# A change to a kernel

A Trainium2 kernel in Tile for eight cores. Each change is traced through the code before it is run; then its result is given, and at the end why.

## The inputs

From the reference program:

~~~python
kernel_name = 'mk_metaformer_d1_conv_nhwc512_r2_6e2c9d'
~~~

The reference program's inputs, by name, type and shape, before any split over the cores:

~~~text
x: bfloat16 [8, 48, 48, 256]
L0_conv_W_in: bfloat16 [256, 1024]
L0_conv_conv_k: bfloat16 [3, 3, 1, 512]
L0_conv_W_xproj: bfloat16 [512, 40]
L0_conv_W_dt: bfloat16 [8, 512]
L0_conv_b_dt: bfloat16 [512]
L0_conv_A_log: bfloat16 [16]
L0_conv_Dskip: bfloat16 [512]
L0_conv_W_dtN: bfloat16 [512, 16]
L0_conv_b_dtN: bfloat16 [16]
L0_conv_ln_g: bfloat16 [512]
L0_conv_ln_b: bfloat16 [512]
L0_conv_W_out: bfloat16 [512, 256]
L0_conv_b_out: bfloat16 [256]
~~~

## The kernel

This version passes the check below.

~~~python
import concourse.bass as bass
import concourse.tile as tile
from concourse import mybir
AF = mybir.ActivationFunctionType
ALU = mybir.AluOpType
BF = mybir.dt.bfloat16
F32 = mybir.dt.float32
I32 = mybir.dt.int32
L = 2304
ORDERED = {
    mybir.EngineType.Activation, mybir.EngineType.DVE, mybir.EngineType.PE, mybir.EngineType.Pool,
}
NKB = 9
D = 512
NST = 16
G = 2
NG = NST // G
def input_shard_spec():
    return {"x": (("core_a", "core_b", "hbm"), None, None, None)}
def kernel(tc: tile.TileContext, ins: dict, outs: list) -> None:
    nc = tc.nc
    P = "L0_conv_"
    x = ins["x"]
    out = outs[0]
    x_flat = x[:, :, :, :].rearrange("o h w c -> (o h w) c")
    out_flat = out[:, :, :, :].rearrange("b h w c -> b (h w) c")
    from contextlib import ExitStack
    with tc.manual_schedule(engines=ORDERED), ExitStack() as es:
        cst = es.enter_context(tc.sbuf_pool(name="cst", bufs=1))
        wk = es.enter_context(tc.sbuf_pool(name="wk", bufs=2))
        sm = es.enter_context(tc.sbuf_pool(name="sm", bufs=3))
        ps_b = es.enter_context(tc.psum_pool(name="ps_b", bufs=2))
        ps_h = es.enter_context(tc.psum_pool(name="ps_h", bufs=2))
        ps_y = es.enter_context(tc.psum_pool(name="ps_y", bufs=1))
        ps_m = es.enter_context(tc.psum_pool(name="ps_m", bufs=2))
        def x_tile(b, tag):
            t = wk.tile([128, 2, 256], BF, name=tag)
            nc.sync.dma_start(
                out=t[:],
                in_=x_flat[256 * b : 256 * b + 256, :].rearrange("(k two) c -> k two c", two=2),
            )
            return t
        x_head = wk.tile([128, 2, 512], BF, name="x_head", bufs=1)
        x_tail = wk.tile([128, 8, 512], BF, name="every", bufs=1)
        def xin(b):
            return (x_head[:, b] if b < 2 else x_tail[:, b - 2]).rearrange("p (two c) -> p two c", two=2)
        def load_x(b0, b1):
            nc.sync.dma_start(
                out=x_head[:] if b0 == 0 else x_tail[:, b0 - 2 : b1 - 2],
                in_=x_flat[256 * b0 : 256 * b1, :].rearrange("(b k two) c -> k b (two c)", k=128, two=2),
            )
        load_x(0, 2)
        W_in = cst.tile([128, 2, 1024], BF, name="W_in")
        win_v = ins[P + "W_in"][:, :].rearrange("(k p) n -> p k n", p=128)
        nc.scalar.dma_start(out=W_in[:, :, 0:512], in_=win_v[:, :, 0:512])
        nc.scalar.preload_act_table_set("natural_log_exp_and_others")
        krow = cst.tile([10, D], BF, name="krow")
        nc.sync.dma_start(out=krow[0:9, :], in_=ins[P + "conv_k"][:, :, :, :].rearrange("a b o d -> (a b o) d"))
        nc.sync.dma_start(out=krow[9:10, :], in_=ins[P + "Dskip"][:].rearrange("(o d) -> o d", o=1))
        alog = cst.tile([1, NST], BF, name="alog")
        nc.sync.dma_start(out=alog[:], in_=ins[P + "A_log"][:].rearrange("(o d) -> o d", o=1))
        load_x(2, 4)
        W_xr = cst.tile([128, 4, 40], BF, name="W_xr")
        nc.sync.dma_start(out=W_xr[:], in_=ins[P + "W_xproj"][:, :].rearrange("(k p) n -> p k n", p=128))
        W_dt = cst.tile([8, D], BF, name="W_dt")
        nc.sync.dma_start(out=W_dt[:], in_=ins[P + "W_dt"][:, :])
        lrow = cst.tile([3, D], BF, name="lrow")
        for i, nm in enumerate(("ln_g", "ln_b", "b_dt")):
            nc.sync.dma_start(out=lrow[i : i + 1, :], in_=ins[P + nm][:].rearrange("(o d) -> o d", o=1))
        W_nr = cst.tile([128, 4, 16], BF, name="W_nr")
        nc.sync.dma_start(out=W_nr[:], in_=ins[P + "W_dtN"][:, :].rearrange("(k p) n -> p k n", p=128))
        bdtN_bf = cst.tile([48, 1], BF, name="bdtN_bf")
        nc.sync.dma_start(out=bdtN_bf[32:48, :], in_=ins[P + "b_dtN"][:].rearrange("(d o) -> d o", o=1))
        load_x(4, 9)
        nc.sync.dma_start(out=W_in[:, :, 512:1024], in_=win_v[:, :, 512:1024])
        W_out = cst.tile([128, 4, 256], BF, name="W_out")
        nc.sync.dma_start(out=W_out[:], in_=ins[P + "W_out"][:, :].rearrange("(k p) n -> p k n", p=128))
        bout_row = cst.tile([1, 256], BF, name="bout_row")
        nc.sync.dma_start(out=bout_row[:], in_=ins[P + "b_out"][:].rearrange("(o d) -> o d", o=1))
        ident = cst.tile([128, 128], BF, name="ident")
        nc.gpsimd.memset(ident[:], 1.0)
        nc.gpsimd.affine_select(
            out=ident[:], in_=ident[:], pattern=[[-1, 128]], compare_op=ALU.is_equal, fill=0.0,
            base=0, channel_multiplier=1,
        )
        ones = cst.tile([1, 128], BF, name="ones")
        nc.gpsimd.memset(ones[:], 1.0)
        W_xp = cst.tile([128, 4, 80], BF, name="W_xp")
        nc.gpsimd.memset(W_xp[:], 0.0)
        W_dtN = cst.tile([128, 4, 48], BF, name="W_dtN")
        nc.gpsimd.memset(W_dtN[:], 0.0)
        xlnT = cst.tile([128, 2, L], BF, name="xlnT")
        xh = cst.tile([128, 4, 50, 50], BF, name="xh")
        nc.gpsimd.memset(xh[:, :, 0, :], 0.0)
        nc.gpsimd.memset(xh[:, :, 49, :], 0.0)
        nc.gpsimd.memset(xh[:, :, 1:49, 0], 0.0)
        nc.gpsimd.memset(xh[:, :, 1:49, 49], 0.0)
        xc = cst.tile([128, 4, L + 2], BF, name="xc")
        nc.gpsimd.memset(xc[:, :, 0:2], 0.0)
        dt = cst.tile([128, 4, L + 2], BF, name="dt")
        nc.gpsimd.memset(dt[:, :, 0:2], 0.0)
        xpT = cst.tile([80, L + 2], BF, name="xpT")
        nc.gpsimd.memset(xpT[:, 0:2], 0.0)
        h_last = cst.tile([128, NG, 4 * G], BF, name="h_last")
        def tok(t, off, b, j):
            a = 256 * b + (0 if j < 0 else 2)
            v = t[:, off, a : a + 256] if off is not None else t[:, a : a + 256]
            v = v.rearrange("p (k two) -> p k two", two=2)
            return v[:, :, 1 if j < 0 else j]
        def stats(src, name):
            st = sm.tile([128, 2, 6], F32, name=name + "_s")
            mv = sm.tile([128, 2, 2], F32, name=name + "_v")
            for p in range(2):
                nc.vector.bn_stats(st[:, p], src[p])
                nc.vector.bn_aggr(mv[:, p], st[:, p])
            return mv
        l1 = {}
        def ln1_stats(bs):
            n = len(bs)
            st = sm.tile([128, n, 2, 6], F32, name=f"l1_s{n}", bufs=2)
            mv = sm.tile([128, n, 2, 2], F32, name=f"l1_v{n}", bufs=2)
            r = sm.tile([128, n, 2], F32, name=f"l1_r{n}", bufs=2)
            m = sm.tile([128, n, 2], F32, name=f"l1_m{n}", bufs=2)
            for i, b in enumerate(bs):
                for j in range(2):
                    nc.vector.bn_stats(st[:, i, j], xin(b)[:, j])
                l1[b] = (r[:, i], m[:, i])
            for i, b in enumerate(bs):
                for j in range(2):
                    nc.vector.bn_aggr(mv[:, i, j], st[:, i, j])
            nc.vector.tensor_scalar(out=r[:], in0=mv[:, :, :, 1], scalar1=1e-6, scalar2=None, op0=ALU.add)
            nc.scalar.activation(r[:], r[:], AF.Ln)
            nc.scalar.activation(r[:], r[:], AF.Exp, scale=-0.5)
            def finish():
                nc.vector.scalar_tensor_tensor(
                    out=m[:], in0=mv[:, :, :, 0], scalar=-1.0, in1=r[:], op0=ALU.mult, op1=ALU.mult
                )
                for b in bs:
                    ln1_apply(b)
            return finish
        head = [True]
        banks = [0]
        def bank():
            banks[0] += 1
            if head[0] and banks[0] % 2:
                return ps_y.tile([128, D], F32, name=("ye", "yo")[banks[0] // 2 % 2])
            return ps_m.tile([128, D], F32, name="mm")
        def ln1_apply(b):
            r, m = l1[b]
            for p in range(2):
                nc.vector.tensor_scalar(
                    out=xin(b)[:, p], in0=xin(b)[:, p], scalar1=r[:, p : p + 1], scalar2=m[:, p : p + 1],
                    op0=ALU.mult, op1=ALU.add,
                )
        def ln1_pe(b):
            tp = ps_m.tile([128, 2, 2, 128], BF, name="mm")
            for kc in range(2):
                for p in range(2):
                    nc.tensor.transpose(tp[:, kc, p, :], xin(b)[:, p, kc * 128 : (kc + 1) * 128], ident[:])
            return tp
        def copy_on(e):
            return nc.scalar.copy if e == "A" else nc.vector.tensor_copy
        def ln1_ev(b, tp, e):
            dst = xlnT[:, :, 256 * b : 256 * b + 256].rearrange("c kc (k two) -> c kc two k", two=2)
            if e == "AV":
                nc.scalar.copy(dst[:, 0], tp[:, 0])
                nc.vector.tensor_copy(dst[:, 1], tp[:, 1])
            else:
                copy_on(e)(dst, tp[:])
        xh_rows = [(0, 7), (7, 17), (17, 25), (25, 33), (33, 41), (41, 48)]
        xc_rows = [(0, 6), (6, 16), (16, 24), (24, 32), (32, 40), (40, 48)]
        def win_pe(g, db):
            r0, r1 = xh_rows[g]
            n = (r1 - r0) * 48
            pt = bank()
            for kc in range(2):
                nc.tensor.matmul(
                    pt[:, 0:n], lhsT=W_in[:, kc, db * 128 : (db + 1) * 128],
                    rhs=xlnT[:, kc, r0 * 48 : r1 * 48], start=(kc == 0), stop=(kc == 1),
                )
            return pt
        def win_ev(g, db, pt, e):
            r0, r1 = xh_rows[g]
            n = (r1 - r0) * 48
            copy_on(e)(xh[:, db, r0 + 1 : r1 + 1, 1:49], pt[:, 0:n].rearrange("p (r c) -> p r c", c=48))
        def conv_pe(g, db):
            r0, r1 = xc_rows[g]
            pt = bank()[:, 0 : 48 * (r1 - r0)].rearrange("p (r c) -> p r c", c=48)
            for tap in range(9):
                dy, dx = tap // 3, tap % 3
                nc.tensor.matmul(
                    pt[:], lhsT=kd[:, db, tap, :],
                    rhs=xh[:, db, r0 + dy : r1 + dy, dx : dx + 48], start=(tap == 0), stop=(tap == 8),
                )
            return pt
        def tsl(g):
            return slice(48 * xc_rows[g][0] + 2, 48 * xc_rows[g][1] + 2)
        def tn(g):
            return 48 * (xc_rows[g][1] - xc_rows[g][0])
        def conv_ev(g, db, pt, e):
            copy_on(e)(xc[:, db, tsl(g)].rearrange("p (r c) -> p r c", c=48), pt)
        def proj_pe(g):
            pt = bank()[0:80]
            for db in range(4):
                nc.tensor.matmul(
                    pt[:, 0 : tn(g)], lhsT=W_xp[:, db, :], rhs=xc[:, db, tsl(g)], start=(db == 0), stop=(db == 3)
                )
            return pt
        def proj_ev(g, pt):
            nc.vector.tensor_copy(xpT[:, tsl(g)], pt[:, 0 : tn(g)])
        def dts_pe(g, db):
            pt = bank()
            nc.tensor.matmul(
                pt[:, 0 : tn(g)], lhsT=W_dt[:, db * 128 : (db + 1) * 128], rhs=xpT[0:8, tsl(g)], start=True, stop=True
            )
            return pt
        def dts_ev(g, db, pt):
            nc.scalar.activation(dt[:, db, tsl(g)], pt[:, 0 : tn(g)], AF.Softplus, bias=bdt_col[:, db : db + 1])
        def dbs_pe(g):
            pt = bank()[0:48]
            for db in range(4):
                nc.tensor.matmul(pt[:, 0 : tn(g)], lhsT=W_dtN[:, db, :], rhs=dt[:, db, tsl(g)], start=(db == 0), stop=(db == 3))
            return pt
        def dbs_ev(g, pt):
            nc.vector.scalar_tensor_tensor(
                out=xpT[32:48, tsl(g)], in0=pt[32:48, 0 : tn(g)], scalar=bdtN_col[32:48], in1=xpT[32:48, tsl(g)],
                op0=ALU.add, op1=ALU.mult,
            )
        szT = {}
        def zs_pe(b, half):
            pt = ps_m.tile([128, 2, 256], F32, name="mm")
            for dd in range(2):
                c0 = 512 + (half * 2 + dd) * 128
                for kc in range(2):
                    nc.tensor.matmul(
                        pt[:, dd], lhsT=W_in[:, kc, c0 : c0 + 128], rhs=xlnT[:, kc, 256 * b : 256 * b + 256],
                        start=(kc == 0), stop=(kc == 1),
                    )
            return pt
        def zs_ev(b, half, pt):
            if half == 0:
                szT[b] = wk.tile([128, 4, 256], BF, name="sz", bufs=5)
            nc.scalar.activation(szT[b][:, half * 2 : half * 2 + 2], pt[:], AF.Silu)
        def exp_tables():
            nc.scalar.preload_act_table_set("natural_log_exp_and_others")
        xres, xrt = {}, {}
        def load_res(b):
            xrt[b] = x_tile(b, "x_res")
        def residual_pe(b, j):
            xr = xrt[b]
            pr = ps_m.tile([128, 256], F32, name="mm")
            szv = szT[b][:].rearrange("p a (k two) -> p a k two", two=2)
            for db in range(4):
                nc.tensor.matmul(pr[:], lhsT=szv[:, db, :, j], rhs=W_gb[:, 1, db, :], start=(db == 0), stop=False)
            nc.tensor.matmul(pr[:], lhsT=ident[:], rhs=xr[:, j], start=False, stop=False)
            nc.tensor.matmul(pr[:], lhsT=ones[:, 0:128], rhs=bout_row[:], start=False, stop=True)
            return pr
        def residual_ev(b, j, pr):
            if j == 0:
                xres[b] = wk.tile([128, 2, 256], F32, name="xres")
            nc.scalar.copy(xres[b][:, j], pr[:])
        prep = {}
        def pdt_pe(b):
            prep.setdefault(b, {})
            dtsum = wk.tile([128, 4, 128], F32, name="dtsum")
            a = 256 * b
            v0 = dt[:, :, a : a + 256].rearrange("p d (k two) -> p d k two", two=2)[:, :, :, 1]
            v1 = dt[:, :, a + 2 : a + 258].rearrange("p d (k two) -> p d k two", two=2)[:, :, :, 0]
            nc.gpsimd.tensor_tensor(out=dtsum[:], in0=v0, in1=v1, op=ALU.add)
            pa = ps_m.tile([128, 2, D], BF, name="mm")
            for j in range(2):
                for db in range(4):
                    nc.tensor.transpose(pa[:, j, db * 128 : (db + 1) * 128], tok(dt, db, b, j), ident[:])
            prep[b]["dtsum"] = dtsum
            return pa
        def pdt_ev(b, pa):
            dtT = wk.tile([128, 2, D], BF, name="dtT")
            nc.vector.tensor_copy(dtT[:], pa[:])
            prep[b]["dtT"] = dtT
        def px_pe(b):
            pa = ps_m.tile([128, 2, D], BF, name="mm")
            for i, j in ((0, 0), (1, -1)):
                for db in range(4):
                    nc.tensor.transpose(pa[:, i, db * 128 : (db + 1) * 128], tok(xc, db, b, j), ident[:])
            return pa
        def px_ev(b, pa):
            xT = wk.tile([128, 3, D], BF, name="xT")
            nc.vector.tensor_copy(xT[:, 0:2], pa[:])
            prep.setdefault(b, {})["xT"] = xT
        def pxo_pe(b):
            pb = ps_m.tile([128, D + 3 * 80], BF, name="mm")
            for i, j in ((0, 0), (1, -1), (2, 1)):
                nc.tensor.transpose(pb[:, D + 80 * i : D + 80 * i + 80], tok(xpT, None, b, j), ident[0:80, 0:80])
            for db in range(4):
                nc.tensor.transpose(pb[:, db * 128 : (db + 1) * 128], tok(xc, db, b, 1), ident[:])
            return pb
        def pxo_ev(b, pb):
            pcv = pb[:, D : D + 240].rearrange("p (i a w) -> p i a w", i=3, w=16)
            bc = wk.tile([128, 5, NST], BF, name="bc")
            nc.vector.tensor_copy(bc[:, 2:4], pcv[:, 0, 2:5:2])
            nc.vector.tensor_copy(bc[:, 4], pcv[:, 1, 2])
            nc.vector.tensor_copy(bc[:, 0:2], pcv[:, 2, 2:5:2])
            nc.vector.tensor_copy(prep[b]["xT"][:, 2], pb[:, 0:D])
            junk = sm.tile([128, NST], F32, name="junk")
            s_o = sm.tile([128, 1], F32, name="s_o")
            nc.vector.scalar_tensor_tensor(
                out=junk[:], in0=bc[:, 0], scalar=1.0, in1=bc[:, 1], op0=ALU.mult, op1=ALU.mult, accum_out=s_o[:],
            )
            sd = wk.tile([128, 128], BF, name="sd")
            nc.vector.tensor_scalar(out=sd[:], in0=ident[:], scalar1=s_o[:], scalar2=None, op0=ALU.mult)
            prep[b].update(bc=bc, sd=sd)
        grp = {}
        pys = {}
        CO, DBE, CE, DBP = range(4)
        def a_exps(s, i):
            b, g = divmod(s, NG)
            if i == 0:
                grp.setdefault(s, {})["wu"] = (wk.tile([128, G, 2, D], BF, name="wu", bufs=5))
            nc.scalar.activation(grp[s]["wu"][:, i], prep[b]["dtT"][:], AF.Exp, scale=a_regs[g * G + i])
        def a_decay(s, i):
            b, g = divmod(s, NG)
            if i == 0:
                grp[s]["a2"] = wk.tile([128, 4, G, 128], F32, name="a2", bufs=3)
            nc.scalar.activation(grp[s]["a2"][:, :, i, :], prep[b]["dtsum"][:], AF.Exp, scale=a_regs[g * G + i])
        def a_pool(s):
            b, g = divmod(s, NG)
            p = prep[b]
            n0 = g * G
            dg = wk.tile([128, 4, G, 128], BF, name="dg", bufs=5)
            nc.gpsimd.affine_select(
                out=dg[:], in_=p["bc"][:, 1:5, n0 : n0 + G].unsqueeze(3).to_broadcast([128, 4, G, 128]),
                pattern=[[0, 4], [0, G], [-1, 128]], compare_op=ALU.is_equal, fill=0.0, base=0, channel_multiplier=1,
            )
            grp.setdefault(s, {})["dg"] = dg
        def a_w(s, i):
            b, g = divmod(s, NG)
            wu = grp[s]["wu"]
            (nc.gpsimd if s else nc.vector).tensor_tensor(out=wu[:, i, 0], in0=wu[:, i, 0], in1=prep[b]["xT"][:, 1, :], op=ALU.mult)
        def carry_pool(s):
            b, g = divmod(s, NG)
            a2 = grp[s]["a2"]
            if b:
                carry = sm.tile([128, 4, G], BF, name="carry")
                nc.gpsimd.tensor_tensor(
                    out=carry[:], in0=a2[:, :, :, 0], in1=h_last[:, g].rearrange("p (a n) -> p a n", a=4), op=ALU.mult
                )
                grp[s]["carry"] = carry
            nc.gpsimd.memset(a2[:, :, :, 0], 0.0)
        def b2_pe(s, half):
            b, g = divmod(s, NG)
            q = grp[s]
            xT, dg, wu = prep[b]["xT"], q["dg"], q["wu"]
            pb = ps_b.tile([128, 2, G, 128], F32, name="b2")
            for dd in range(2):
                db = half * 2 + dd
                ds = slice(db * 128, (db + 1) * 128)
                nc.tensor.matmul(
                    pb[:, dd].rearrange("p n k -> p (n k)"), lhsT=xT[:, 0, ds],
                    rhs=dg[:, DBE].rearrange("p n k -> p (n k)"), start=(dd == 0), stop=False, skip_group_check=True,
                )
                for i in range(G):
                    nc.tensor.matmul(
                        pb[:, dd, i, :], lhsT=wu[:, i, 0, ds], rhs=dg[:, DBP, i, :], start=False,
                        stop=(not b and dd == 1 and i == G - 1), skip_group_check=True,
                    )
            if b:
                nc.tensor.matmul(
                    pb[:, :, :, 0], lhsT=ident[:], rhs=q["carry"][:, half * 2 : half * 2 + 2, :],
                    start=False, stop=True, skip_group_check=True,
                )
            q["b2", half] = pb
        def scan(s, half):
            q = grp[s]
            if half == 0:
                q["h"] = wk.tile([128, 4, G, 128], BF, name="h", bufs=2)
            nc.vector.tensor_tensor_scan(
                q["h"][:, half * 2 : half * 2 + 2].rearrange("p a n k -> p (a n k)"),
                q["a2"][:, half * 2 : half * 2 + 2].rearrange("p a n k -> p (a n k)"),
                q["b2", half][:].rearrange("p a n k -> p (a n k)"), 0.0, ALU.mult, ALU.add,
            )
        def h_keep(s):
            b, g = divmod(s, NG)
            if b + 1 < NKB:
                nc.gpsimd.tensor_copy(h_last[:, g].rearrange("p (a n) -> p a n", a=4), grp[s]["h"][:, :, :, 127])
        def h_pe(s, half):
            q = grp[s]
            if half == 0:
                q["ph"] = ps_h.tile([128, G, D], BF, name="hT")
            for i in range(G):
                for db in (2 * half, 2 * half + 1):
                    nc.tensor.transpose(q["ph"][:, i, db * 128 : (db + 1) * 128], q["h"][:, db, i, :], ident[:])
        def h_ev(s, e):
            q = grp[s]
            q["hT"] = wk.tile([128, G, D], BF, name="hTs", bufs=3)
            copy_on(e)(q["hT"][:], q["ph"][:])
        def u_mul(s):
            q = grp[s]
            uv = q["wu"][:, :, 1, :]
            nc.vector.tensor_tensor(out=uv, in0=uv, in1=q["hT"][:], op=ALU.mult)
        def y_pe(s):
            b, g = divmod(s, NG)
            q = grp.pop(s)
            if g == 0:
                pys[b] = [ps_y.tile([128, D], F32, name="ye"), ps_y.tile([128, D], F32, name="yo")]
            py = pys[b]
            dg, hT, wu = q["dg"], q["hT"], q["wu"]
            for i in range(G):
                nc.tensor.matmul(py[0][:], lhsT=dg[:, CE, i, :], rhs=hT[:, i, :], start=(g == 0 and i == 0), stop=False, skip_group_check=True)
            if g == 0:
                nc.tensor.matmul(py[1][:], lhsT=prep[b]["sd"][:], rhs=prep[b]["xT"][:, 2, :], start=True, stop=False, skip_group_check=True)
            for i in range(G):
                nc.tensor.matmul(py[1][:], lhsT=dg[:, CO, i, :], rhs=wu[:, i, 1, :], start=False, stop=False, skip_group_check=True)
            if g == 0:
                for j in range(2):
                    for db in range(4):
                        ds = slice(db * 128, (db + 1) * 128)
                        nc.tensor.matmul(
                            py[j][:, ds], lhsT=tok(xc, db, b, j), rhs=kd[:, db, 9, :], start=False, stop=False,
                            skip_group_check=True,
                        )
        post = {}
        def post_a(b, j):
            py = pys[b]
            if j == 0:
                nm = sm.tile([128, 2], F32, name="nm")
                r = sm.tile([128, 2], F32, name="l2_r")
                mv = stats([py[0][:], py[1][:]], "l2")
                nc.vector.tensor_scalar(out=nm[:], in0=mv[:, :, 0], scalar1=-1.0, scalar2=None, op0=ALU.mult)
                nc.vector.tensor_scalar(out=r[:], in0=mv[:, :, 1], scalar1=1e-5, scalar2=None, op0=ALU.add)
                post[b] = dict(r=r, nm=nm, yc=wk.tile([128, 2, D], BF, name="yc", bufs=1))
            q = post[b]
            nc.vector.tensor_scalar(
                out=q["yc"][:, j], in0=py[j][:], scalar1=q["nm"][:, j : j + 1], scalar2=None, op0=ALU.add
            )
            if j == 1:
                pys.pop(b)
        def rsqrt(r):
            nc.scalar.activation(r[:], r[:], AF.Ln)
            nc.scalar.activation(r[:], r[:], AF.Exp, scale=-0.5)
        def pt_pe(b):
            yc = post[b]["yc"]
            pt = ps_m.tile([128, 2, 4, 128], BF, name="mm")
            for j in range(2):
                for db in range(4):
                    nc.tensor.transpose(pt[:, j, db, :], yc[:, j, db * 128 : (db + 1) * 128], ident[:])
            return pt
        def pt_ev(b, pt):
            gT = wk.tile([128, 2, 4, 128], BF, name="gT", bufs=1)
            nc.vector.tensor_tensor(
                out=gT[:], in0=pt[:], in1=szT[b][:].rearrange("p a (k two) -> p two a k", two=2), op=ALU.mult
            )
            post[b]["gT"] = gT
        def po_pe(b):
            gT = post[b]["gT"]
            po = ps_m.tile([128, 2, 256], F32, name="mm")
            for j in range(2):
                for db in range(4):
                    nc.tensor.matmul(po[:, j], lhsT=gT[:, j, db, :], rhs=W_gb[:, 0, db, :], start=(db == 0), stop=(db == 3))
            return po
        def po_ev(b, po):
            q = post[b]
            t = wk.tile([128, 2, 256], F32, name="t", bufs=1)
            for j in range(2):
                nc.vector.scalar_tensor_tensor(
                    out=t[:, j], in0=po[:, j], scalar=q["r"][:, j : j + 1], in1=xres[b][:, j], op0=ALU.mult, op1=ALU.add
                )
            mv = stats([t[:, 0], t[:, 1]], "l3")
            r = sm.tile([128, 2], F32, name="l3_r")
            nc.vector.tensor_scalar(out=r[:], in0=mv[:, :, 1], scalar1=1e-5, scalar2=None, op0=ALU.add)
            q.update(t=t, mv=mv, r=r)
        batch_of = {}
        for bs in ([0, 1, 2], [3, 4, 5], [6, 7], [8]):
            for i, b in enumerate(bs):
                batch_of[b] = (bs, i)
        bt = {}
        def batch_tile(pool, shape, M, dtp, name):
            full = pool.tile([6 if v == "M" else v for v in shape], dtp, name=name, bufs=1)
            return full[tuple(slice(0, M if v == "M" else v) for v in shape)]
        def ln3(b, e):
            q = post[b]
            t, mv, r = q["t"], q["mv"], q["r"]
            bs, i = batch_of[b]
            if i == 0:
                bt["ln"] = batch_tile(wk, [128, "M", 88], 2 * len(bs), F32, "ln")
                bt["o"] = batch_tile(wk, [128, "M", 256], 2 * len(bs), BF, "o")
            ln, o = bt["ln"], bt["o"]
            m = sm.tile([128, 2], F32, name="l3_m")
            nc.vector.scalar_tensor_tensor(out=m[:], in0=mv[:, :, 0], scalar=-1.0, in1=r[:], op0=ALU.mult, op1=ALU.mult)
            r1 = sm.tile([128, 2], F32, name="r1")
            nc.vector.tensor_scalar(out=r1[:], in0=r[:], scalar1=1.0, scalar2=None, op0=ALU.add)
            for j in range(2):
                jj = 2 * i + j
                mj, rj, r1j = m[:, j : j + 1], r[:, j : j + 1], r1[:, j : j + 1]
                e.tensor_scalar(out=o[:, jj], in0=t[:, j], scalar1=r1j, scalar2=mj, op0=ALU.mult, op1=ALU.add)
                e.tensor_scalar(out=ln[:, jj, 0:64], in0=t[:, j, 0:64], scalar1=rj, scalar2=mj, op0=ALU.mult, op1=ALU.add)
                e.tensor_scalar(out=ln[:, jj, 64:88], in0=t[:, j, 64:88], scalar1=r1j, scalar2=mj, op0=ALU.mult, op1=ALU.add)
        def ffn(bs, ln, o):
            M = 2 * len(bs)
            V = nc.vector
            def st(shape, dtp, name):
                return batch_tile(sm, shape, M, dtp, name)
            hot = st([128, "M", 64], F32, "hot")
            V.tensor_scalar(out=hot[:], in0=ln[:, :, 0:64], scalar1=0.5, scalar2=None, op0=ALU.is_gt)
            wv = st([128, 3, "M", 16], F32, "wv")
            for q, c0 in enumerate((32, 40, 48)):
                V.tensor_tensor(
                    out=wv[:, q], in0=hot[:, :, c0 : c0 + 16], in1=wt16[:].unsqueeze(1).to_broadcast([128, M, 16]), op=ALU.mult
                )
            m3 = st([128, 3, "M"], F32, "m3")
            V.tensor_reduce(out=m3[:], in_=wv[:], op=ALU.max, axis=mybir.AxisListType.X)
            f3 = st([128, 3, "M"], F32, "f3")
            V.tensor_scalar(out=f3[:], in0=m3[:], scalar1=-1.0, scalar2=16.0, op0=ALU.mult, op1=ALU.add)
            V.scalar_tensor_tensor(out=f3[:], in0=m3[:], scalar=0.5, in1=f3[:], op0=ALU.is_gt, op1=ALU.mult)
            vi = st([128, 2, "M"], I32, "vi")
            V.scalar_tensor_tensor(out=vi[:, 0], in0=f3[:, 1], scalar=16.0, in1=f3[:, 0], op0=ALU.mult, op1=ALU.add)
            V.tensor_copy(vi[:, 1], f3[:, 2])
            sh = st([128, 2, "M"], I32, "sh")
            V.tensor_tensor(out=sh[:, 0], in0=vi[:, 0], in1=vi[:, 1], op=ALU.logical_shift_left)
            V.tensor_tensor(out=sh[:, 1], in0=vi[:, 0], in1=vi[:, 1], op=ALU.logical_shift_right)
            rl = st([128, 2, 2, "M"], I32, "rl")
            V.tensor_scalar(out=rl[:, 0], in0=sh[:], scalar1=15, scalar2=None, op0=ALU.bitwise_and)
            V.tensor_scalar(out=rl[:, 1], in0=sh[:], scalar1=4, scalar2=15, op0=ALU.logical_shift_right, op1=ALU.bitwise_and)
            rf = st([128, 2, 2, "M"], F32, "rf")
            V.tensor_copy(rf[:], rl[:])
            act = st([128, 2, "M"], F32, "act")
            V.tensor_tensor(out=act[:, 0], in0=hot[:, :, 0], in1=hot[:, :, 39], op=ALU.mult)
            V.tensor_tensor(out=act[:, 1], in0=hot[:, :, 0], in1=act[:, 0], op=ALU.subtract)
            V.tensor_tensor(out=act[:, 1], in0=act[:, 1], in1=hot[:, :, 40], op=ALU.mult)
            for v in range(2):
                V.scalar_tensor_tensor(out=rf[:, v], in0=rf[:, v], scalar=1.0, in1=act[:], op0=ALU.add, op1=ALU.mult)
            res = st([128, 2, "M"], F32, "res")
            V.tensor_tensor(out=res[:], in0=rf[:, :, 0], in1=rf[:, :, 1], op=ALU.add)
            oh = st([128, 2, "M", 16], F32, "oh")
            for v, c0 in ((0, 64), (1, 72)):
                V.tensor_tensor(
                    out=oh[:, v], in0=iota16[:].unsqueeze(1).to_broadcast([128, M, 16]),
                    in1=res[:, v].unsqueeze(2).to_broadcast([128, M, 16]), op=ALU.is_equal,
                )
                V.scalar_tensor_tensor(
                    out=ln[:, :, c0 : c0 + 16], in0=oh[:, v], scalar=2.0, in1=ln[:, :, c0 : c0 + 16],
                    op0=ALU.mult, op1=ALU.add,
                )
            V.tensor_copy(o[:, :, 64:88], ln[:, :, 64:88])
        def send(b, o):
            bs, i = batch_of[b]
            every = wk.tile([128, 8, 512], BF, name="every", bufs=1)
            with tc.collective(replica_groups=[list(range(8))], shared_outs=[every[:]], sems=1) as cc:
                (recv,) = cc.sems
                cc.remote_dma_broadcast_einops(
                    every[:], o[:, 2 * i : 2 * i + 2].rearrange("p a c -> p (a c)"), remote_sem=recv, repeat="R p f -> S p R f"
                )
                cc.wait_inc(recv, 16, acquire=[every[:]])
            nc.sync.dma_start(
                out=out_flat[:, 256 * b : 256 * b + 256, :].rearrange("r (k two) c -> k r (two c)", two=2),
                in_=every[:],
            )
        pending = []
        def run_item(it):
            pe, ev = it[:2]
            if len(it) > 2:
                flush()
            t = pe()
            pending.append(lambda: ev(t))
            if len(pending) > (3 if head[0] else 1):
                pending.pop(0)()
        def flush():
            while pending:
                pending.pop(0)()
        def I_ln1(b, e):
            return (lambda: ln1_pe(b), lambda t: ln1_ev(b, t, e))
        def I_win(g, db, e):
            return (lambda: win_pe(g, db), lambda t: win_ev(g, db, t, e)) + ((1,) if db == 0 else ())
        def I_conv(g, db, e):
            return (lambda: conv_pe(g, db), lambda t: conv_ev(g, db, t, e))
        def I_proj(g):
            return (lambda: proj_pe(g), lambda t: proj_ev(g, t), 1)
        def I_dts(g, db):
            return (lambda: dts_pe(g, db), lambda t: dts_ev(g, db, t)) + ((1,) if db == 0 else ())
        def I_dbs(g):
            return (lambda: dbs_pe(g), lambda t: dbs_ev(g, t))
        def I_zs(b, half):
            return (lambda: zs_pe(b, half), lambda t: zs_ev(b, half, t))
        def I_res(b, j):
            return (lambda: residual_pe(b, j), lambda t: residual_ev(b, j, t))
        def I_prep(b):
            return [
                (lambda: pdt_pe(b), lambda t: pdt_ev(b, t)),
                (lambda: px_pe(b), lambda t: px_ev(b, t)),
                (lambda: pxo_pe(b), lambda t: pxo_ev(b, t)),
            ]
        def I_wins(g, es="AAAA"):
            return [I_win(g, db, es[db]) for db in range(4)]
        def I_convs(g, es="AVAV"):
            return [I_conv(g, db, es[db]) for db in range(4)]
        kcol = cst.tile([128, 4, 10], BF, name="kcol")
        kp = ps_m.tile([128, 4, 16], BF, name="mm")
        for db in range(4):
            nc.tensor.transpose(kp[:, db, 0:10], krow[:, db * 128 : (db + 1) * 128], ident[0:10, 0:10])
        fin01 = ln1_stats([0, 1])
        nc.vector.tensor_copy(kcol[:], kp[:, :, 0:10])
        kd = cst.tile([128, 4, 10, 128], BF, name="kd")
        for db in range(4):
            nc.gpsimd.affine_select(
                out=kd[:, db], in_=kcol[:, db, :].unsqueeze(2).to_broadcast([128, 10, 128]),
                pattern=[[0, 10], [-1, 128]], compare_op=ALU.is_equal, fill=0.0,
                base=0, channel_multiplier=1,
            )
        fin01()
        for b in (0, 1):
            run_item(I_ln1(b, "AV"))
        flush()
        for it in I_wins(0, "AVAV"):
            run_item(it)
        a_row = cst.tile([1, NST], F32, name="a_row")
        nc.scalar.activation(a_row[:], alog[:], AF.Exp)
        nc.vector.tensor_scalar(out=a_row[:], in0=a_row[:], scalar1=-1.0, scalar2=None, op0=ALU.mult)
        a_regs = []
        def load_a(n0, n1):
            for n in range(n0, n1):
                r = nc.scalar.alloc_register(f"a_reg{n}")
                nc.scalar.reg_load(r, a_row[0:1, n : n + 1].bitcast(I32))
                a_regs.append(r)
        flush()
        fin23 = ln1_stats([2, 3])
        fin23()
        convs = I_convs(0, "AAAA")
        run_item(convs[0])
        flush()
        load_a(0, 5)
        run_item(convs[1])
        flush()
        load_a(5, 10)
        nc.vector.tensor_copy(W_xp[:, :, 0:8], W_xr[:, :, 0:8])
        nc.vector.tensor_copy(W_xp[:, :, 32:48], W_xr[:, :, 8:24])
        nc.vector.tensor_copy(W_xp[:, :, 64:80], W_xr[:, :, 24:40])
        nc.vector.tensor_copy(W_dtN[:, :, 32:48], W_nr[:])
        bdtN_col = cst.tile([48, 1], F32, name="bdtN_col")
        nc.vector.tensor_copy(bdtN_col[32:48], bdtN_bf[32:48])
        run_item(convs[2])
        run_item(I_ln1(2, "V"))
        flush()
        load_a(10, 16)
        run_item(convs[3])
        run_item(I_ln1(3, "V"))
        lp = ps_m.tile([128, 4, 4], BF, name="mm")
        for db in range(4):
            nc.tensor.transpose(lp[:, db, 0:3], lrow[:, db * 128 : (db + 1) * 128], ident[0:3, 0:3])
        flush()
        lcol = cst.tile([128, 4, 3], BF, name="lcol")
        nc.vector.tensor_copy(lcol[:], lp[:, :, 0:3])
        bdt_col = cst.tile([128, 4], F32, name="bdt_col")
        nc.vector.tensor_copy(bdt_col[:], lp[:, :, 2])
        iota16 = cst.tile([128, 16], F32, name="iota16")
        nc.gpsimd.iota(iota16[:], pattern=[[1, 16]], base=1, channel_multiplier=0,
                       allow_small_or_imprecise_dtypes=True)
        run_item(I_proj(0))
        flush()
        p_dt, p_x, p_xo = I_prep(0)
        run_item(I_dts(0, 0))
        run_item(p_x)
        for db in range(1, 4):
            run_item(I_dts(0, db))
        flush()
        exp_tables()
        wins = I_wins(1, "VVVV")
        run_item(I_dbs(0))
        run_item(wins[0])
        run_item(wins[1])
        flush()
        run_item(p_dt)
        run_item(p_xo)
        flush()
        head[0] = False
        slots = {s: [] for s in range(NKB * NG + 4)}
        bursts = {}
        def spread(s0, s1, items):
            n = len(items)
            for i, it in enumerate(items):
                slots[s0 + (i * (s1 - s0)) // n].append(it)
        def burst(s, items):
            bursts[s] = items
        def R(b):
            return [I_res(b, 0), I_res(b, 1)]
        spread(0, 3, [I_conv(1, db, "AVAV"[db]) for db in range(4)] + [I_proj(1)])
        burst(3, [I_dts(1, db) for db in range(4)])
        spread(4, 6, [I_dbs(1)] + I_prep(1))
        spread(6, 7, [I_ln1(4, "V")])
        burst(7, [I_zs(b, h) for b in (0, 1, 2) for h in range(2)])
        spread(8, 10, R(0) + I_prep(2) + I_wins(2)[:2])
        spread(10, 19, I_wins(2)[2:] + [I_ln1(5, "V"), I_ln1(6, "V")] + I_convs(2)[:1] + I_wins(3)[:1] + I_convs(2)[1:2]
               + R(1) + I_wins(3)[1:2] + I_convs(2)[2:3] + I_wins(3)[2:3] + I_convs(2)[3:]
               + I_wins(3)[3:] + [I_proj(2)] + I_convs(3) + [I_proj(3)])
        burst(19, [I_dts(g, db) for g in (2, 3) for db in range(4)])
        spread(20, 22, [I_dbs(2), I_dbs(3)] + I_prep(3))
        burst(22, [I_zs(b, h) for b in (3, 4, 5) for h in range(2)])
        spread(23, 24, R(2))
        spread(24, 33, [I_ln1(7, "V"), I_ln1(8, "V")] + I_wins(4) + I_prep(4) + I_convs(4)[:1] + I_wins(5)[:2] + R(3)
               + I_convs(4)[1:2])
        spread(33, 42, I_wins(5)[2:] + I_convs(4)[2:3] + I_prep(5) + I_convs(4)[3:] + [I_proj(4)] + R(4) + I_convs(5)
               + [I_proj(5)])
        burst(42, [I_dts(g, db) for g in (4, 5) for db in range(4)])
        spread(43, 46, [I_dbs(4), I_dbs(5)] + I_prep(6))
        burst(46, [I_zs(b, h) for b in (6, 7, 8) for h in range(2)])
        spread(47, 48, R(5))
        spread(48, 53, I_prep(7) + R(6))
        spread(56, 61, I_prep(8) + R(7))
        spread(64, 68, R(8))
        S = NKB * NG
        early = {s: [] for s in range(S + 8)}
        late = {s: [] for s in range(S + 8)}
        mid = {s: [] for s in range(S + 8)}
        def start(s):
            a_exps(s, 0)
            a_exps(s, 1)
            a_decay(s, 0)
            a_decay(s, 1)
            a_pool(s)
            a_w(s, 0)
            a_w(s, 1)
        start(0)
        carry_pool(0)
        b2_pe(0, 0)
        b2_pe(0, 1)
        run_item(wins[2])
        run_item(wins[3])
        flush()
        start(1)
        W_gb = cst.tile([128, 2, 4, 256], BF, name="W_gb")
        for v in range(2):
            for db in range(4):
                nc.gpsimd.tensor_tensor(
                    out=W_gb[:, v, db], in0=W_out[:, db],
                    in1=lcol[:, db, v : v + 1].to_broadcast([128, 256]), op=ALU.mult,
                )
        wt16 = cst.tile([128, 16], F32, name="wt16")
        nc.vector.tensor_scalar(out=wt16[:], in0=iota16[:], scalar1=-1.0, scalar2=17.0, op0=ALU.mult, op1=ALU.add)
        load_res(0)
        def behind(b, s):
            late[s + 1].append(lambda: rsqrt(post[b]["r"]))
            slots.setdefault(s + 1, []).insert(0, (lambda: pt_pe(b), lambda t: pt_ev(b, t)))
            slots.setdefault(s + 2, []).insert(0, (lambda: po_pe(b), lambda t: po_ev(b, t), 1))
            late[s + 3].append(flush)
            mid[s + 4].append(lambda: rsqrt(post[b]["r"]))
            late[s + 4].append(lambda: ln3(b, nc.gpsimd))
            bs, i = batch_of[b]
            if i == len(bs) - 1:
                ln, o = (lambda: bt["ln"]), (lambda: bt["o"])
                late[s + 5].append(lambda: ffn(bs, bt["ln"], bt["o"]))
                for k, bb in enumerate(bs):
                    late[s + 5 + 2 * k].append(lambda bb=bb: send(bb, bt["o"]))
        for i, b in enumerate(range(4, NKB)):
            fin = []
            mid[2 * i].append(lambda b=b, fin=fin: fin.append(ln1_stats([b])))
            late[2 * i + 1].append(lambda fin=fin: fin[0]())
        for s in range(S + 2):
            b, g = divmod(s, NG)
            ph = []
            items = list(slots[s]) if s in slots else []
            bu = bursts.get(s, [])
            if s < S and g == 0 and b + 1 < NKB:
                load_res(b + 1)
            for f in early[s]:
                f()
            ahead = s + 2 < S
            if 1 <= s <= S:
                h_keep(s - 1)
            if s + 1 < S:
                carry_pool(s + 1)
            e = "V" if (s - 1) % 4 == 3 else "A"
            hv = 1 <= s <= S
            pos = [[], [], [], []]
            allit = items + list(bu)
            if bu:
                if ahead:
                    a_pool(s + 2)
                    for i in range(G):
                        a_exps(s + 2, i)
                        a_w(s + 2, i)
                if hv and e == "A":
                    h_ev(s - 1, e)
                if ahead:
                    a_decay(s + 2, 0)
                    a_decay(s + 2, 1)
            elif ahead:
                a_pool(s + 2)
                a_exps(s + 2, 0)
                a_w(s + 2, 0)
            for i, it in enumerate(allit):
                pos[(i * 4) // len(allit)].append(it)
            if s >= 2:
                y_pe(s - 2)
            for it in pos[0]:
                run_item(it)
            if s < S:
                scan(s, 0)
            if not bu:
                if hv and e == "A":
                    h_ev(s - 1, e)
                if ahead:
                    a_exps(s + 2, 1)
                    a_w(s + 2, 1)
            done = (s - 2) // NG if s >= 9 and (s - 2) % NG == NG - 1 else None
            if done is not None:
                post_a(done, 0)
            for it in pos[1]:
                run_item(it)
            for f in mid[s]:
                f()
            if s + 1 < S:
                b2_pe(s + 1, 0)
            if s < S:
                h_pe(s, 0)
            for it in pos[2]:
                run_item(it)
            if ahead and not bu:
                a_decay(s + 2, 0)
            if s < S:
                scan(s, 1)
            if done is not None:
                post_a(done, 1)
            if s + 1 < S:
                b2_pe(s + 1, 1)
            if s < S:
                h_pe(s, 1)
            if hv:
                if e == "V":
                    h_ev(s - 1, e)
                u_mul(s - 1)
            for it in pos[3]:
                run_item(it)
            if ahead and not bu:
                a_decay(s + 2, 1)
            if bu:
                flush()
                exp_tables()
            if g == 5:
                flush()
            if done is not None:
                flush()
                behind(done, s)
            for f in late[s]:
                f()
        for s in range(S + 2, S + 8):
            for f in early[s] + mid[s]:
                f()
            for it in slots.get(s, []):
                run_item(it)
            flush()
            for f in late[s]:
                f()
~~~

## The check

Each version is built for the chip and then run in the instruction-level simulator with its race detector on. The run must end, and the outputs must be finite and agree with the reference within bounds. A version can fail by a data race, a semaphore race, a deadlock, NaN or inf, wrong values, a read of memory that it has not written, or a refusal by the build. The simulator fills memory that was never written with NaN and refuses most reads of bytes that still belong to an earlier tile. Tile gives a tile its slot at its first write; tiles of one tag take their slots in the order in which the code first writes them, while other ready work may be reordered; a deadlock over slots is found when the kernel is built.

## Change 1, to the kernel above

~~~diff
--- before.py
+++ after.py
@@ -8,7 +8,7 @@
 I32 = mybir.dt.int32
 L = 2304
 ORDERED = {
-    mybir.EngineType.Activation, mybir.EngineType.DVE, mybir.EngineType.PE, mybir.EngineType.Pool,
+    mybir.EngineType.Activation, mybir.EngineType.Pool,
 }
 NKB = 9
 D = 512
@@ -53,7 +53,7 @@
         W_in = cst.tile([128, 2, 1024], BF, name="W_in")
         win_v = ins[P + "W_in"][:, :].rearrange("(k p) n -> p k n", p=128)
         nc.scalar.dma_start(out=W_in[:, :, 0:512], in_=win_v[:, :, 0:512])
-        nc.scalar.preload_act_table_set("natural_log_exp_and_others")
+        nc.scalar.preload_act_table_set("exp_and_others")
         krow = cst.tile([10, D], BF, name="krow")
         nc.sync.dma_start(out=krow[0:9, :], in_=ins[P + "conv_k"][:, :, :, :].rearrange("a b o d -> (a b o) d"))
         nc.sync.dma_start(out=krow[9:10, :], in_=ins[P + "Dskip"][:].rearrange("(o d) -> o d", o=1))
@@ -83,6 +83,8 @@
             out=ident[:], in_=ident[:], pattern=[[-1, 128]], compare_op=ALU.is_equal, fill=0.0,
             base=0, channel_multiplier=1,
         )
+        mhalf = cst.tile([128, 4], F32, name="mhalf")
+        nc.gpsimd.memset(mhalf[:], -0.5)
         ones = cst.tile([1, 128], BF, name="ones")
         nc.gpsimd.memset(ones[:], 1.0)
         W_xp = cst.tile([128, 4, 80], BF, name="W_xp")
@@ -114,6 +116,8 @@
                 nc.vector.bn_stats(st[:, p], src[p])
                 nc.vector.bn_aggr(mv[:, p], st[:, p])
             return mv
+        def rsqrt(r, n):
+            nc.gpsimd.tensor_tensor(out=r, in0=r, in1=mhalf[:, 0:n], op=ALU.pow)
         l1 = {}
         def ln1_stats(bs):
             n = len(bs)
@@ -129,8 +133,7 @@
                 for j in range(2):
                     nc.vector.bn_aggr(mv[:, i, j], st[:, i, j])
             nc.vector.tensor_scalar(out=r[:], in0=mv[:, :, :, 1], scalar1=1e-6, scalar2=None, op0=ALU.add)
-            nc.scalar.activation(r[:], r[:], AF.Ln)
-            nc.scalar.activation(r[:], r[:], AF.Exp, scale=-0.5)
+            rsqrt(r[:].rearrange("p n j -> p (n j)"), 2 * n)
             def finish():
                 nc.vector.scalar_tensor_tensor(
                     out=m[:], in0=mv[:, :, :, 0], scalar=-1.0, in1=r[:], op0=ALU.mult, op1=ALU.mult
@@ -239,10 +242,14 @@
             return pt
         def zs_ev(b, half, pt):
             if half == 0:
-                szT[b] = wk.tile([128, 4, 256], BF, name="sz", bufs=5)
-            nc.scalar.activation(szT[b][:, half * 2 : half * 2 + 2], pt[:], AF.Silu)
+                szT[b] = wk.tile([128, 4, 256], BF, name="sz", bufs=3)
+            th = wk.tile([128, 2, 256], F32, name="th")
+            nc.scalar.activation(th[:], pt[:], AF.Tanh, scale=0.5)
+            nc.vector.scalar_tensor_tensor(
+                out=szT[b][:, half * 2 : half * 2 + 2], in0=th[:], scalar=1.0, in1=pt[:], op0=ALU.add, op1=ALU.mult
+            )
         def exp_tables():
-            nc.scalar.preload_act_table_set("natural_log_exp_and_others")
+            nc.scalar.preload_act_table_set("exp_and_others")
         xres, xrt = {}, {}
         def load_res(b):
             xrt[b] = x_tile(b, "x_res")
@@ -434,9 +441,6 @@
             )
             if j == 1:
                 pys.pop(b)
-        def rsqrt(r):
-            nc.scalar.activation(r[:], r[:], AF.Ln)
-            nc.scalar.activation(r[:], r[:], AF.Exp, scale=-0.5)
         def pt_pe(b):
             yc = post[b]["yc"]
             pt = ps_m.tile([128, 2, 4, 128], BF, name="mm")
@@ -581,7 +585,7 @@
         def I_zs(b, half):
             return (lambda: zs_pe(b, half), lambda t: zs_ev(b, half, t))
         def I_res(b, j):
-            return (lambda: residual_pe(b, j), lambda t: residual_ev(b, j, t))
+            return (lambda: residual_pe(b, j), lambda t: residual_ev(b, j, t)) + ((1,) if j == 0 else ())
         def I_prep(b):
             return [
                 (lambda: pdt_pe(b), lambda t: pdt_ev(b, t)),
@@ -647,7 +651,7 @@
             nc.tensor.transpose(lp[:, db, 0:3], lrow[:, db * 128 : (db + 1) * 128], ident[0:3, 0:3])
         flush()
         lcol = cst.tile([128, 4, 3], BF, name="lcol")
-        nc.vector.tensor_copy(lcol[:], lp[:, :, 0:3])
+        nc.vector.tensor_scalar(out=lcol[:], in0=lp[:, :, 0:3], scalar1=0.5, scalar2=None, op0=ALU.mult)
         bdt_col = cst.tile([128, 4], F32, name="bdt_col")
         nc.vector.tensor_copy(bdt_col[:], lp[:, :, 2])
         iota16 = cst.tile([128, 16], F32, name="iota16")
@@ -673,38 +677,46 @@
         head[0] = False
         slots = {s: [] for s in range(NKB * NG + 4)}
         bursts = {}
-        def spread(s0, s1, items):
-            n = len(items)
-            for i, it in enumerate(items):
-                slots[s0 + (i * (s1 - s0)) // n].append(it)
+        def spread(s0, s1, *parts):
+            seq = [(c, it) for c, its in parts for it in its]
+            total, done = sum(c for c, _ in seq), 0.0
+            for c, it in seq:
+                slots[s0 + int((done + c / 2) * (s1 - s0) / total)].append(it)
+                done += c
         def burst(s, items):
             bursts[s] = items
         def R(b):
             return [I_res(b, 0), I_res(b, 1)]
-        spread(0, 3, [I_conv(1, db, "AVAV"[db]) for db in range(4)] + [I_proj(1)])
-        burst(3, [I_dts(1, db) for db in range(4)])
-        spread(4, 6, [I_dbs(1)] + I_prep(1))
-        spread(6, 7, [I_ln1(4, "V")])
-        burst(7, [I_zs(b, h) for b in (0, 1, 2) for h in range(2)])
-        spread(8, 10, R(0) + I_prep(2) + I_wins(2)[:2])
-        spread(10, 19, I_wins(2)[2:] + [I_ln1(5, "V"), I_ln1(6, "V")] + I_convs(2)[:1] + I_wins(3)[:1] + I_convs(2)[1:2]
-               + R(1) + I_wins(3)[1:2] + I_convs(2)[2:3] + I_wins(3)[2:3] + I_convs(2)[3:]
-               + I_wins(3)[3:] + [I_proj(2)] + I_convs(3) + [I_proj(3)])
-        burst(19, [I_dts(g, db) for g in (2, 3) for db in range(4)])
-        spread(20, 22, [I_dbs(2), I_dbs(3)] + I_prep(3))
-        burst(22, [I_zs(b, h) for b in (3, 4, 5) for h in range(2)])
-        spread(23, 24, R(2))
-        spread(24, 33, [I_ln1(7, "V"), I_ln1(8, "V")] + I_wins(4) + I_prep(4) + I_convs(4)[:1] + I_wins(5)[:2] + R(3)
-               + I_convs(4)[1:2])
-        spread(33, 42, I_wins(5)[2:] + I_convs(4)[2:3] + I_prep(5) + I_convs(4)[3:] + [I_proj(4)] + R(4) + I_convs(5)
-               + [I_proj(5)])
-        burst(42, [I_dts(g, db) for g in (4, 5) for db in range(4)])
-        spread(43, 46, [I_dbs(4), I_dbs(5)] + I_prep(6))
-        burst(46, [I_zs(b, h) for b in (6, 7, 8) for h in range(2)])
-        spread(47, 48, R(5))
-        spread(48, 53, I_prep(7) + R(6))
-        spread(56, 61, I_prep(8) + R(7))
-        spread(64, 68, R(8))
+        def Z(b):
+            return [I_zs(b, 0), I_zs(b, 1)]
+        def L1(b):
+            return [I_ln1(b, "V")]
+        CONV, WIN, ZS, RES, PREP, ONE, PROJ = 1.8, 0.45, 0.55, 0.8, 0.5, 0.45, 0.8
+        def dts_run(s, g):
+            burst(s, [I_dts(g, db) for db in range(4)])
+        spread(0, 3, (CONV, I_convs(1)), (PROJ, [I_proj(1)]))
+        dts_run(3, 1)
+        spread(4, 6, (PROJ, [I_dbs(1)]), (PREP, I_prep(1)))
+        spread(6, 10, (ONE, L1(4)), (ZS, Z(0)), (WIN, I_wins(2)), (RES, R(0)), (ZS, Z(1)))
+        spread(10, 14, (CONV, I_convs(2)[:2]), (PREP, I_prep(2)), (RES, R(1)))
+        spread(14, 20, (CONV, I_convs(2)[2:]), (PROJ, [I_proj(2)]), (ONE, L1(5) + L1(6)), (WIN, I_wins(3)[:2]), (ONE, L1(7) + L1(8)))
+        dts_run(20, 2)
+        spread(21, 22, (PROJ, [I_dbs(2)]), (PREP, I_prep(3)))
+        spread(22, 28, (ZS, Z(2)), (WIN, I_wins(3)[2:]), (RES, R(2)), (CONV, I_convs(3)),
+               (PROJ, [I_proj(3)]))
+        dts_run(28, 3)
+        spread(29, 30, (PROJ, [I_dbs(3)]), (PREP, I_prep(4)))
+        spread(30, 38, (ZS, Z(3)), (WIN, I_wins(4)[:2]), (RES, R(3)), (WIN, I_wins(4)[2:]), (CONV, I_convs(4)[:1]), (PREP, I_prep(5)),
+               (CONV, I_convs(4)[1:2]))
+        spread(38, 44, (ZS, Z(4)), (CONV, I_convs(4)[2:3]), (RES, R(4)), (CONV, I_convs(4)[3:]), (PROJ, [I_proj(4)]))
+        dts_run(44, 4)
+        spread(45, 46, (PROJ, [I_dbs(4)]), (PREP, I_prep(6)))
+        spread(46, 52, (ZS, Z(5)), (WIN, I_wins(5)[:2]), (RES, R(5)), (WIN, I_wins(5)[2:]), (CONV, I_convs(5)), (PROJ, [I_proj(5)]))
+        dts_run(52, 5)
+        spread(53, 54, (PROJ, [I_dbs(5)]), (PREP, I_prep(7)))
+        spread(54, 58, (ZS, Z(6)), (PREP, I_prep(8)), (RES, R(6)))
+        spread(59, 66, (ZS, Z(7) + Z(8)), (RES, R(7)))
+        spread(66, 70, (RES, R(8)))
         S = NKB * NG
         early = {s: [] for s in range(S + 8)}
         late = {s: [] for s in range(S + 8)}
@@ -736,11 +748,11 @@
         nc.vector.tensor_scalar(out=wt16[:], in0=iota16[:], scalar1=-1.0, scalar2=17.0, op0=ALU.mult, op1=ALU.add)
         load_res(0)
         def behind(b, s):
-            late[s + 1].append(lambda: rsqrt(post[b]["r"]))
+            late[s + 1].append(lambda: rsqrt(post[b]["r"][:], 2))
             slots.setdefault(s + 1, []).insert(0, (lambda: pt_pe(b), lambda t: pt_ev(b, t)))
             slots.setdefault(s + 2, []).insert(0, (lambda: po_pe(b), lambda t: po_ev(b, t), 1))
             late[s + 3].append(flush)
-            mid[s + 4].append(lambda: rsqrt(post[b]["r"]))
+            mid[s + 4].append(lambda: rsqrt(post[b]["r"][:], 2))
             late[s + 4].append(lambda: ln3(b, nc.gpsimd))
             bs, i = batch_of[b]
             if i == len(bs) - 1:
~~~

### Trace

1. Hunks in order.
 - `ORDERED` loses DVE and PE.
 - Both table preloads name `exp_and_others`.
 - New `mhalf` [128,4] F32 in `cst`, memset on Pool.
 - `rsqrt(r, n)` becomes one Pool `tensor_tensor` with `ALU.pow`; it replaces Ln/Exp in `ln1_stats` and in `behind`. The old `rsqrt` goes.
 - `sz` falls from 5 slots to 3; new tag `th` (2 slots, F32 [128,2,256]); Silu becomes Tanh on ACT plus a DVE multiply.
 - `I_res(b, 0)` gains a flush.
 - `lcol` is scaled by 0.5.
 - `spread` takes weighted parts, and the whole plan is rewritten.

2. Names and shapes of `rsqrt`. `nc.gpsimd.memset(mhalf[:], -0.5)` stands before the first call, on the same queue. The n=2 call flattens r to 4 columns against `mhalf[:, 0:4]`; n=1 gives 2, and the `behind` calls use 2. All operands are SBUF F32, so Pool's ban on PSUM is not touched. The Trainium skill does not say whether Pool accepts `pow`; this stays a small residue. The values are (var+eps)^-0.5 with var+eps positive, so no NaN arises.

3. When does each `rsqrt` run? `late[s+1]` treats `l2_r`, and `po_ev` is emitted from s+2. `late[s+3]` flushes, so `q.update(... r=r)` has replaced r before `mid[s+4]`. The lambda looks up `post[b]["r"]` at call time. `finish()` reads r after the pow in code order, so Tile places that wait.

4. Silu algebra. th = tanh(z/2), and (th+1)*z = 2*silu(z). `W_gb` multiplies `W_out` by `lcol` columns 0 and 1, both halved, and both uses of `szT` go through `W_gb`. `bdt_col` is copied from `lp[:, :, 2]`, not from `lcol`, so b_dt stays whole. The DVE op has one PSUM input (`pt`) and one SBUF input (`th`), and the skill's PSUM page allows one. ACT and DVE read the same bank, but DVE needs `th`, so the reads are ordered.

5. Tables. The Trainium skill's ScalarE page lists tanh beside exp in `exp_and_others`. Softplus remains, in bursts followed by `exp_tables()`. The skill says the back end inserts a load before each activation that needs one. A preload only moves cost.

6. Space. `sz` gives back 2 × 2048 = 4096 bytes, and `th` takes 2 × 2048 = 4096. `mhalf` adds 16. In bytes: `cst` about 97250, `wk` about 106368, `sm` about 5220, total about 208838 before the 16 and any padding. The skill gives about 208 KiB = 212992. There is room.

7. Do three `sz` slots close a cycle? `done` is b at s = 9+8b, and `pt_pe(b)` is in slot 10+8b. Z(3) starts at 30 and needs `pt_ev(0)`, about 10; Z(4) at 38 needs 18; Z(5) at 46 needs 26; Z(6) at 54 needs 34. Z(7) and Z(8) lie at 59 to 62 and need 42 and 50. Every release comes earlier in code order.

8. Is `szT[b]` written before R(b)? An `I_zs` evacuation may still be pending when a residual follows. The flush on `I_res(b, 0)` emits it first. R(1) comes after Z(1), at 10 to 14. The half-1 multiply is therefore always emitted before the residual matmuls.

9. `xres` has 2 slots and is read by `po_ev(b)` in slot 11+8b. By the formula: R(0) 8 and 9, po 11. R(2): total 11.6, 2.4·6/11.6 = 1.24 gives 23 and 1.65 gives 23, po 27. R(3): 32 and 32, po 35. R(4): 40 and 41, po 43. R(6): 56 and 57, po 59. R(7): 4.79 gives 63 and 6.26 gives 65, po 67. R(8): 67 and 69, po 75. For reuse, R(2) at 23 follows po(0) at 11, and R(8) at 67 follows po(6) at 59. `po` also flushes.

10. `x_res`: `load_res(2)` at s=8 precedes R(0) at 8 and 9 in code. Does that lock? The sync queue is not ordered, the DMA only waits for its slot, and R(0) needs `x_res[0]`, loaded before. Nothing R(0) needs comes from the waiting load.

11. Projection chain. wins(2) reaches token 1200, block 4: L1(4) is at 6, ahead of it, and its apply is at `late[1]`. wins(3) reaches 1584, block 6: L1(5) and L1(6) are listed before it. L1(7) and L1(8) finish by 20, after `late[9]`, and before the first `send` at `late[30]` reuses `every`. convs(2) needs xh to image row 24, and wins(2) ends at 25; convs(4) needs row 40, wins(4) ends at 41. A pending `win_ev` for db 3 cannot hurt conv db 0, which reads `xh[:, 0]`. `I_proj` and the first `I_dts` flush.

12. Preps must precede s = 8b-2. prep(1) ends in 5 (limit 6), prep(2) in 12 (14), prep(3) in 21 (22), prep(4) in 29 (30), prep(5) in 36 (38), prep(6) in 45 (46), prep(7) in 53 (54), prep(8) in 56 (62). `if g == 5: flush()` at 5, 21, 29, 45, 53 emits the last evacuation; for prep(2) and prep(5) the flush in `late[12]` and `late[36]` does. Tokens: prep(3) needs 1024, g2 gives 1152; prep(6) needs 1792, g4 gives 1920; prep(7) needs 2048, g5 gives 2304. prep(8) takes the slots of prep(6), whose last readers are `a_exps`, `a_decay` and `a_pool` for 55 at s=53 and `b2_pe(55)` at s=54, earlier than 55.

13. PE unordered: can `b2`, `zs_pe` or `po_pe` break on `start` bits? In `b2_pe` only the dd=0 matmul clears the bank; it is the tile's first write, which brings the slot, and dd=1 needs the same `xT` copy and `dg`. The carry matmul overlaps all earlier ones. In `po_pe` and `zs_pe` two groups share a bank, and interleaving them would lose a partial sum by the skill's zero-region rule. Their operands become ready together, and matmuls complete in issue order. The printed code gives no reason for a swap.

14. DVE unordered: Tile's dependencies still carry each read after write, and the carry and scan chains run through tiles. ACT and Pool keep their order, so `a_regs` loads stay ahead of the uses.

15. Weighing: no certain fault stands. Residues are Pool `pow` and matmul interleaving in shared banks. The riskiest new access is the `szT` write into three slots, closed by `pt_ev(b-3)` lying earlier in every case and by the flush in `I_res`. A pass is expected.

Verdict before the run: it passes the check (chance of passing: 73 in 100).

### Result

The version passed the check.

## Why change 1 passed

A near version deadlocked:

~~~text
concourse.bass_interp.DeadlockException: Deadlock detected!
Tile x_res_2892 (needed by I-2893, InstDMACopy from kernel.py::38) is waiting for a slot of tag 'x_res' (without tag= or offset=, a tile's tag is its name) of pool 'wk' (bufs=2); all of that tag's slots are held by x_res_1642, x_res_2243.
Tile every_2817 (needed by I-2819, InstRemoteDMABroadcastHostgenTriggerAnt from kernel.py::551) is waiting for a slot of tag 'every' (without tag= or offset=, a tile's tag is its name) of pool 'wk' (bufs=1); all of that tag's slots are held by every_118.
If the tiles on a line above must be live at the same time, raise bufs= for their tag or give some of them another tag.
[cut]
~~~

From that version to this one (the hunks that bear on the fault; 2 others are left out):

~~~diff
--- before.py
+++ after.py
@@ -698,23 +698,24 @@
         dts_run(3, 1)
         spread(4, 6, (PROJ, [I_dbs(1)]), (PREP, I_prep(1)))
-        spread(6, 10, (ONE, L1(4)), (ZS, Z(0)), (RES, R(0)), (WIN, I_wins(2)), (ZS, Z(1)))
+        spread(6, 10, (ONE, L1(4)), (ZS, Z(0)), (WIN, I_wins(2)), (RES, R(0)), (ZS, Z(1)))
         spread(10, 14, (CONV, I_convs(2)[:2]), (PREP, I_prep(2)), (RES, R(1)))
-        spread(14, 20, (CONV, I_convs(2)[2:]), (PROJ, [I_proj(2)]), (ONE, L1(5) + L1(6)), (WIN, I_wins(3)[:2]))
+        spread(14, 20, (CONV, I_convs(2)[2:]), (PROJ, [I_proj(2)]), (ONE, L1(5) + L1(6)), (WIN, I_wins(3)[:2]), (ONE, L1(7) + L1(8)))
         dts_run(20, 2)
         spread(21, 22, (PROJ, [I_dbs(2)]), (PREP, I_prep(3)))
-        spread(22, 28, (ZS, Z(2)), (RES, R(2)), (WIN, I_wins(3)[2:]), (CONV, I_convs(3)),
+        spread(22, 28, (ZS, Z(2)), (WIN, I_wins(3)[2:]), (RES, R(2)), (CONV, I_convs(3)),
                (PROJ, [I_proj(3)]))
         dts_run(28, 3)
         spread(29, 30, (PROJ, [I_dbs(3)]), (PREP, I_prep(4)))
-        spread(30, 38, (ZS, Z(3)), (RES, R(3)), (ONE, L1(7)), (WIN, I_wins(4)), (CONV, I_convs(4)[:1]), (PREP, I_prep(5)),
+        spread(30, 38, (ZS, Z(3)), (WIN, I_wins(4)[:2]), (RES, R(3)), (WIN, I_wins(4)[2:]), (CONV, I_convs(4)[:1]), (PREP, I_prep(5)),
                (CONV, I_convs(4)[1:2]))
-        spread(38, 44, (ZS, Z(4)), (RES, R(4)), (CONV, I_convs(4)[2:]), (PROJ, [I_proj(4)]))
+        spread(38, 44, (ZS, Z(4)), (CONV, I_convs(4)[2:3]), (RES, R(4)), (CONV, I_convs(4)[3:]), (PROJ, [I_proj(4)]))
         dts_run(44, 4)
         spread(45, 46, (PROJ, [I_dbs(4)]), (PREP, I_prep(6)))
-        spread(46, 52, (ZS, Z(5)), (RES, R(5)), (ONE, L1(8)), (WIN, I_wins(5)), (CONV, I_convs(5)), (PROJ, [I_proj(5)]))
+        spread(46, 52, (ZS, Z(5)), (WIN, I_wins(5)[:2]), (RES, R(5)), (WIN, I_wins(5)[2:]), (CONV, I_convs(5)), (PROJ, [I_proj(5)]))
         dts_run(52, 5)
         spread(53, 54, (PROJ, [I_dbs(5)]), (PREP, I_prep(7)))
-        spread(54, 62, (ZS, Z(6)), (RES, R(6)), (PREP, I_prep(8)))
-        spread(62, 70, (ZS, Z(7)), (RES, R(7)), (ZS, Z(8)), (RES, R(8)))
+        spread(54, 58, (ZS, Z(6)), (PREP, I_prep(8)), (RES, R(6)))
+        spread(59, 66, (ZS, Z(7) + Z(8)), (RES, R(7)))
+        spread(66, 70, (RES, R(8)))
         S = NKB * NG
         early = {s: [] for s in range(S + 8)}
~~~

The easiest place to break was the single slot of tag `every`. `x_tail` takes it first (`name="every", bufs=1`), and each `send` writes a new `every` tile. The first send stands at `late[30]`: `done` is 2 at s=25, and batch `[0, 1, 2]` sends at s+5. Here every read of `x_tail` stands before that, the last being `ln1_pe(8)`.

The line that secures it is `spread(14, 20, ... (ONE, L1(7) + L1(8)))`. Its weights total 7.1, so L1(8) lands in slot 19, after its apply at `late[9]`.

The near version put `(ONE, L1(7))` in `spread(30, 38, ...)`, slot 32, and `(ONE, L1(8))` in `spread(46, 52, ...)`, slot 47. Its message says `every_2817` waits while `every_118` holds the slot; that tile is `x_tail`. Pool stays in `ORDERED`, so later Pool work queues behind the broadcast, and the blocks leading to L1(8) need that work.

The line about `x_res_2892` is likely a consequence: by code order it is `load_res(5)` at s=32, waiting for R(3), which that version placed in slot 31, past the blocked send.

The rule, from the message and the check's slot statement: when all of its tag's slots are held, a tile waits until a holder is released, and the last reads of that holder must not depend on work that an ordered engine queues behind the waiter.

On a chip. No chip run of this version is shown, and a pass in the simulator leaves that open.

The trace in hindsight. The forecast was right. Step 11 decided it: L1(7) and L1(8) "finish by 20" and "before the first `send` at `late[30]` reuses `every`". Recounted, they land by slot 19. The other slots, the space sums (97250, 106368, 5220) and the prep limits also recount as written. 

Step 15 named the `szT` slots as the riskiest access; the near run shows that `every` was the tighter one, though step 11 had closed it. Step 2's doubt about Pool `pow` is settled for the build and simulator. Step 13 rested on a guess about the scheduler's order among ready matmuls; the skill's Tile page gives two TensorE instructions on one bank of one tensor queue order, so the two groups keep their order.

To carry over. When a schedule moves work in a kernel that reuses a one-slot tag, compare the last read of the old tile with the first write of the next in code order. Check too whether that read depends on an ordered engine queued behind the waiting write.
